# A change to a kernel

A Trainium2 kernel in raw Bass. Each change is traced through the code before it is run; then its result is given, and at the end why.

## The inputs

The reference program's inputs, by name, type and shape:

~~~text
L0_attn_a_x: float32 [8, 512, 128]
L0_attn_a_w_qkv: float32 [384, 128]
L0_attn_a_b_qkv: float32 [384]
L0_attn_a_w_out: float32 [128, 128]
L0_attn_a_b_out: float32 [128]
L0_attn_b_Wq: float32 [128, 128]
L0_attn_b_Wk: float32 [128, 128]
L0_attn_b_Wv: float32 [128, 128]
L0_attn_b_Wo: float32 [128, 128]
L0_ffn_w_gate: int32 [384, 128]
L0_ffn_w_up: int32 [384, 128]
L0_ffn_w_down: int32 [128, 384]
~~~

## The kernel

This version passes the check below. Parts that the changes do not touch are left out, as marked.

~~~python
import math
from contextlib import ExitStack
import concourse.bass as bass
from concourse import mybir
ALU = mybir.AluOpType
ACT = mybir.ActivationFunctionType
F32 = mybir.dt.float32
BF16 = mybir.dt.bfloat16
I32 = mybir.dt.int32
AX_X = mybir.AxisListType.X
P = 128
EPS = 1e-5
NEG = -1e30
QSCALE = 8.0 ** -0.5
CLIP = 1e-8
LOG_CLIP = math.log(CLIP)
DMA = 16
def hybrid_block(nc, x, w_qkv, b_qkv, w_out, b_out, wq_b, wk_b, wv_b, wo_b, w_gate, w_up, w_down, out):
    B, T, D = x.shape
    H, HD = 16, D // 16
    NT = T // P
    FC = w_gate.shape[0] // P
    RATIO = min(8, max(1, T // 64))
    L = T // RATIO
    GPT = P // RATIO
    HH = min(128, int(T * 0.1))
    NK = L + HH
    assert D == P and T == 512 and NK <= P
    Q_PART = (0, 0, 1, 1, 0, 2)
    K_PART = (0, 1, 0, 1, 2, 0)
    NPAIR = len(Q_PART)
    AL = 4
    A_SC = AL + NPAIR * HD
    A_MX = A_SC + 3
    B_SC = NPAIR * HD
    B_MX = B_SC + 3
    HF = P // 2
    H2 = H // 2
    FIRST_TILES = (((0, None),), ((1, None),), ((0, 3), (0, 1)), ((1, 3), (1, 1)), ((0, 2), (1, 2)))
    NF = len(FIRST_TILES)
    TILES = (((0, 0),), ((1, 0), (3, T - P)), ((2, 0),))
    WIDTH = (T, T, T - 2 * P)
    SHARE = (1, 1, 2)
    with ExitStack() as ctx:
        def sb(name, shape, dt=F32):
            return ctx.enter_context(nc.sbuf_tensor(name, shape, dt))
        def sem(name):
            return ctx.enter_context(nc.semaphore(name))
        bank = [ctx.enter_context(nc.psum_tensor(f"bank{i}", [P, 512], F32)) for i in range(8)]
# ... lines 50 to 84 left out
        XN = (0, 1, 1, 1)
        qf = sb("qf", [P, 2, T])
        rest = sb("rest", [P, 2, T])
        part = sb("part", [P, 2, 3, T], BF16)
# ... lines 89 to 129 left out
        NE = 8
        E = setup[:, :].rearrange("p (n t) -> p n t", n=NE)
        alibi = setup[0:1, 22 * P:].bitcast(BF16).rearrange("p (a t) -> p a t", a=AL + 1)
        NS = 4
# ... lines 134 to 136 left out
        Z = [sb(f"Z{s}", [P, H, NT]) for s in range(2)]
# ... lines 138 to 160 left out
        part_dram = [nc.dram_tensor(f"part_dram{s}", [B, P, 2, 3, T], BF16, kind="Internal").ap() for s in range(2)]
        x2_dram = nc.dram_tensor("x2_dram", [B, T, D], F32, kind="Internal").ap()
        nm_dram = [nc.dram_tensor(f"nm_dram{s}", [B, H, 3, T], BF16, kind="Internal").ap() for s in range(2)]
        kcp_dram = nc.dram_tensor("kcp_dram", [B, P, 3, NK], BF16, kind="Internal").ap()
# ... lines 165 to 180 left out
        s_kd = sem("small_key_parts_in_dram")
        s_pd = [sem(f"parts_in_dram{s}") for s in range(2)]
        s_stack = [[sem(f"stacks_loaded{s}_half{f}") for f in range(2)] for s in range(2)]
        s_nd = [sem(f"maxima_in_dram{s}") for s in range(2)]
# ... lines 185 to 191 left out
        s_hi = [sem(f"high_and_mid_parts{s}") for s in range(2)]
        s_rest = [sem(f"rests_and_low_parts{s}") for s in range(2)]
        s_nm = sem("causal_maxima_joined")
        s_ma = [sem(f"maxima_act_parts{s}") for s in range(2)]
# ... lines 196 to 230 left out
        def stack_rows(st_, j, base):
            return st_[base + j * HD:base + (j + 1) * HD, :, :]
# ... lines 233 to 259 left out
                    sp.dma_start(kst[0][A_SC + r:A_SC + r + 1, :, :], ones_row).then_inc(s_rows, DMA)
                    sp.dma_start(kcst[B_SC + r:B_SC + r + 1, :, :],
                                 alibi[:, AL:AL + 1, 0:NK].broadcast_to([1, H, NK])).then_inc(s_rows, DMA)
            @block.gpsimd
            def _(pool):
                pool.memset(identf[:, :], 0.0)
                pool.memset(onesf[:, :], 1.0)
                pool.memset(maskw[:, :, :], 0.0)
                pool.memset(maskr[:, :, :], 0.0)
                pool.memset(tri[:, :], 1.0)
                pool.memset(neghalf[:, :], -0.5)
                pool.memset(eps[:, :], EPS)
                pool.memset(vA[:, :, :, :], 1.0)
                pool.memset(vsm[:, :, :], 1.0)
                pool.memset(alibi[:, AL:AL + 1, :], 1.0)
                pool.memset(group[:, :, :], 1.0).then_inc(s_const, 1)
                pool.wait_ge(s_const, 1)
                pool.affine_select(out=identf[:, :], in_=identf[:, :], compare_op=ALU.not_equal, fill=1.0, base=0,
                                   pattern=[[-1, P]], channel_multiplier=1)
                pool.affine_select(out=maskw[:, 0, 1:HF], in_=maskw[:, 0, 1:HF], compare_op=ALU.not_equal, fill=1.0,
                                   base=-1, pattern=[[-1, HF - 1]], channel_multiplier=1)
                pool.affine_select(out=maskw[:, 0, HF:P], in_=maskw[:, 0, HF:P], compare_op=ALU.not_equal, fill=1.0,
                                   base=0, pattern=[[0, HF]], channel_multiplier=1)
                pool.affine_select(out=maskw[:, 1, HF:P], in_=maskw[:, 1, HF:P], compare_op=ALU.not_equal, fill=1.0,
                                   base=0, pattern=[[-1, HF]], channel_multiplier=1)
                pool.affine_select(out=maskw[:, 2, 0:HF], in_=maskw[:, 2, 0:HF], compare_op=ALU.not_equal, fill=1.0,
                                   base=0, pattern=[[-1, HF]], channel_multiplier=1)
                pool.affine_select(out=maskw[:, 3, HF:P - 1], in_=maskw[:, 3, HF:P - 1], compare_op=ALU.not_equal,
                                   fill=1.0, base=0, pattern=[[-1, HF - 1]], channel_multiplier=1)
                pool.affine_select(out=maskw[:, 3, 0:HF], in_=maskw[:, 3, 0:HF], compare_op=ALU.not_equal, fill=1.0,
                                   base=1 - HF, pattern=[[0, HF]], channel_multiplier=1)
                pool.affine_select(out=maskr[:, 1, :], in_=maskr[:, 1, :], compare_op=ALU.is_ge, fill=NEG, base=0,
                                   pattern=[[1, HF]], channel_multiplier=-1)
                pool.affine_select(out=maskr[:, 2, :], in_=maskr[:, 2, :], compare_op=ALU.is_ge, fill=NEG, base=0,
                                   pattern=[[-1, HF]], channel_multiplier=1)
                pool.affine_select(out=maskr[:, 0, :], in_=maskr[:, 0, :], compare_op=ALU.is_ge, fill=NEG, base=0,
                                   pattern=[[1, HF]], channel_multiplier=-1)
                pool.affine_select(out=maskr[:, 3, :], in_=maskr[:, 3, :], compare_op=ALU.is_ge, fill=NEG, base=0,
                                   pattern=[[-1, HF]], channel_multiplier=1).then_inc(s_const, 1)
                pool.wait_ge(s_const, 2)
                pool.affine_select(out=maskr[:, 0, :], in_=maskr[:, 0, :], compare_op=ALU.not_equal, fill=NEG, base=0,
                                   pattern=[[0, HF]], channel_multiplier=1)
                pool.affine_select(out=maskr[:, 3, :], in_=maskr[:, 3, :], compare_op=ALU.not_equal, fill=NEG,
                                   base=1 - HF, pattern=[[0, HF]], channel_multiplier=1)
                pool.affine_select(out=tri[:, :], in_=tri[:, :], compare_op=ALU.is_gt, fill=0.0, base=0,
                                   pattern=[[-1, P]], channel_multiplier=1)
                pool.affine_select(out=group[:, :, :], in_=group[:, :, :], compare_op=ALU.is_ge, fill=0.0, base=0,
                                   pattern=[[P, NT], [-RATIO, L]], channel_multiplier=1).then_inc(s_const, 1)
                pool.wait_ge(s_const, 3)
                pool.affine_select(out=group[:, :, :], in_=group[:, :, :], compare_op=ALU.is_ge, fill=0.0,
                                   base=RATIO - 1, pattern=[[-P, NT], [RATIO, L]], channel_multiplier=-1)
                pool.iota(iota_i[:, :], pattern=[[1, HH]], base=0, channel_multiplier=0)
                pool.iota(alibi_i[:, 0, :], pattern=[[-256, T // 256], [0, 256]], base=0, channel_multiplier=0)
                pool.iota(alibi_i[:, 1, :], pattern=[[0, T // 256], [-1, 256]], base=0, channel_multiplier=0)
                pool.iota(alibi_i[:, 2, :], pattern=[[256, T // 256], [0, 256]], base=0, channel_multiplier=0)
                pool.iota(alibi_i[:, 3, :], pattern=[[0, T // 256], [1, 256]], base=0, channel_multiplier=0
                          ).then_inc(s_const, 1)
            @block.scalar
            def _(act):
                act.preload_act_table_set("natural_log_exp_and_others")
                for n, dst in enumerate((wqkvT[:, 0:P], wqkvT[:, P:2 * P], wqkvT[:, 2 * P:3 * P], woutT[:, :])):
                    act.wait_ge(s_wtr, n + 1)
                    act.activation(dst, bank[n][:, 0:P], ACT.Copy).then_inc(s_wev, 1)
                for i, w in enumerate((wgT, wuT, wdT)):
                    for c in range(FC):
                        n = 4 + i * FC + c
                        act.wait_ge(s_wtr, n + 1)
                        act.activation(w[:, c, :], bank[n % 8][:, 0:P], ACT.Copy).then_inc(s_wev, 1)
            @block.vector
            def _(dve):
                dve.memset(quads[:, :], 0.0).then_inc(s_cdve, 1)
                dve.wait_ge(s_cdve, 1)
                for q in range(NT):
                    last = dve.memset(quads[32 * q:32 * q + 1, :], 1.0)
                last.then_inc(s_cdve, 1)
                dve.wait_ge(s_const, 4)
                dve.tensor_copy(iota_f[:, :], iota_i[:, :]).then_inc(s_cdve, 1)
                dve.tensor_copy(alibi[:, 0:AL, :], alibi_i[:, :, :]).then_inc(s_cdve, 1)
                dve.wait_ge(s_w, 14 * DMA)
                dve.memset(bank[5][:, :], 0.0)
                dve.memset(bank[6][:, :], 0.0)
                dve.tensor_scalar(bqs[:, :], bqk[:, 0:1], QSCALE, None, ALU.mult).then_inc(s_cdve, 1)
                dve.tensor_scalar(wfp[:, :, :], wint[:, :, :], 1.0 / 127.0, None, ALU.mult).then_inc(s_wfp, 1)
            @block.tensor
            def _(pe):
                pe.wait_ge(s_const, 4)
                pe.wait_ge(s_w, 14 * DMA)
                for n in range(4):
                    pe.transpose(bank[n][:, 0:P], wload[:, n, :], identf[:, :]).then_inc(s_wtr, 1)
                pe.wait_ge(s_wfp, 1)
                for i in range(3):
                    for c in range(FC):
                        n = 4 + i * FC + c
                        if n >= 8:
                            pe.wait_ge(s_wev, n - 7)
                        pe.transpose(bank[n % 8][:, 0:P], wfp[:, i, c * P:(c + 1) * P], identf[:, :]).then_inc(s_wtr, 1)
                pe.wait_ge(s_wev, 4 + 3 * FC)
        RING = (bank[0], bank[1])
        INFL = bank[6]
        RN = len(RING)
        QROWS = 32
        HPQ = P // QROWS
        NG = H // HPQ
        NMAIN = NT * H
        INFL_LAG = 5
        LEAD = 1
        STT_LAG = 2
        N1 = NF * H2
        GANG = [(c, j) for c in range(3) for j in range(0, HPQ, SHARE[c])]
        G2 = len(GANG)
        N2 = G2 * NG
        CHUNK_END = [max(i for i, (e, _) in enumerate(GANG) if e == c) for c in range(3)]
        FIRST = 52
        FRONT = -1000
        HEAD_START = 10
        X_LOAD = FRONT - 62
        P_STATS = FRONT - 39
        P_TURN = FRONT - 34
        P_Q, P_K = FRONT - 32, FRONT - 28
        P_STORE = FRONT - 22
        P_HALF = (FRONT - 12, FRONT + 8)
        P_V = 24
        A1_AT = FRONT
        A_JOIN = (FRONT + 21, FRONT + 41)
        A_TMAX = (FRONT + 23, FRONT + 43)
        A_ROWS = (FRONT + 27, FRONT + 47)
        FRONT_END = FRONT + 60
        A2_AT = (31, 41, 51, 61)
        WEIGH = tuple(A2_AT[g] + (6, 10, 12)[c] for g in range(NG) for c in range(3))
        X_AGAIN = 47
        XBO = 58
        A_OUT, A_PROJ, A_STATS, A_LNT = 79, 82, 84, 89
        A_GATE, A_UP, A_DOWN = (91, 93, 95), (97, 99, 101), 104
        F_STATS, F_LNT = 106, 111
        F_Q, F_K, F_KTOK, F_VTOK = 113, 115, 117, 119
        F_STORE = 120
        F_HALF = (122, 130)
        C_SQ = (120, 122)
        C_N2 = 123
        C_NT = (137, 148)
        C_WT, C_KW, C_SUM = 170, 176, 180
        M_AT = 128
        M_END = M_AT + NMAIN
        R_COL, R_ROW, R_PICK = M_END + 6, M_END + 10, M_END + 17
        K_PARTS = R_PICK + 2
        K_LOAD = 221
        S_QLOAD = (223,) * (B - 1) + (M_END + 4,)
        V_PLACE = 228
        S1_AT = 232
        S_TMAX = 250
        S_ROWS = 254
        S2_AT = tuple(263 + 6 * g for g in range(NG))
        S_X2 = 292
        S_OUT, S_PROJ, S_STATS, S_LNT = 294, 300, 307, 313
        S_GATE, S_UP, S_DOWN = (315, 317, 319), (321, 323, 325), 328
        S_STORE = 330
        SLOTS = FIRST + NMAIN * (B - 1) + S_STORE + 2
        LATE = B - 3
        ALONE = ((0, 0), (1, 0), (2, 0), (3, B - 1))
        def slot(b, a):
            if a < FRONT_END:
                a -= FRONT + (0 if b else HEAD_START)
            elif b == B - 3 and a >= S2_AT[0]:
                a = S2_AT[0] + 2 + (a - S2_AT[0]) // 2 if a < S_OUT else a - 10
            elif b == B - 2 and V_PLACE - 4 <= a < S_OUT:
                a = (V_PLACE - 4 + (a - V_PLACE + 4) // 4 if a < S1_AT else V_PLACE - 2 + (a - S1_AT) // 2
                     if a < S_TMAX - 2 else a - 14 if a < S_ROWS + 1 else 241 + (a - S_ROWS) // 2 if a < S2_AT[0]
                     else 246 + (a - S2_AT[0]) // 2)
            elif b == B - 2 and a >= S_OUT:
                a -= 12
            return FIRST + NMAIN * b + a
        LEAVE = tuple(a + 13 for a in A2_AT), tuple(a + 7 for a in S2_AT)
        TURN = tuple(a + 15 for a in A2_AT), tuple(a + 9 for a in S2_AT)
        OUT_AT, PROJ_AT = (A_OUT, S_OUT), (A_PROJ, S_PROJ)
        GATE, UP, DOWN = (A_GATE, S_GATE), (A_UP, S_UP), (A_DOWN, S_DOWN)
        STATS, LN_TURN = (P_STATS, A_STATS, F_STATS, S_STATS), (P_TURN, A_LNT, F_LNT, S_LNT)
        uses = []
        def use(k, b, a, *name):
            uses.append(((slot(b, a), b, a), k, name))
        for b in range(B):
            for u in range(4):
                use(None, b, LN_TURN[u], "ln", u, b)
            for c in range(2):
                use(None, b, (P_Q, P_K)[c], "qk", 0, c, b)
                use(None, b, (F_Q, F_K)[c], "qk", 1, c, b)
                use(None, b, (F_KTOK, F_VTOK)[c], "tok", c, b)
                use(None, b, C_NT[c], "norm", c, b)
                use(None, b, A_TMAX[c], "tmax", 0, c, b)
            use(None, b, P_V, "v", b)
            use(None, b, S_TMAX, "tmax", 1, 0, b)
            for u in range(N1):
                use((3, 0)[u % 2] if b < 2 else 3, b, A1_AT + u, "a1", b, u)
            for u in range(N2):
                a = A2_AT[u // G2] + u % G2
                use((4, 1)[u % 2] if slot(b, a) < FIRST + M_AT - 4 else 4, b, a, "a2", b, u)
            for h in range(H):
                use((3, 4)[h % 2] if b >= LATE else 3, b, S1_AT + h, "s1", b, h)
                use((3, 4)[h % 2] if b >= LATE else 4, b, S2_AT[h // HPQ] + h % HPQ, "s2", b, h)
            for g in range(NG):
                use(5, b, WEIGH[3 * g], "heads", 0, g, b)
                use(5, b, S2_AT[g] + 6, "heads", 1, g, b)
            for k in range(2):
                for g in range(NG):
                    use(None, b, TURN[k][g], "turn", k, g, b)
                use(None, b, OUT_AT[k], "out", k, b)
                use(None, b, PROJ_AT[k], "proj", k, b)
                for c in range(FC):
                    use(None, b, GATE[k][c], "gate", k, c, b)
                    use(None, b, UP[k][c], "up", k, c, b)
                use(None, b, DOWN[k], "down", k, b)
            use(None, b, C_WT, "wt", b)
            use(None, b, C_SUM, "sum", b)
            use(None, b, R_COL, "col", b)
            use(None, b, R_ROW, "row", b)
            use(None, b, R_PICK, "pick", b)
        uses.sort(key=lambda e: e[0])
        place, when = {}, {}
        written = {k: 0 for k in range(8)}
        others = 0
        for moment, k, name in uses:
            if k is None:
                k = (7, 2)[others % 2]
                others += 1
            place[name] = (k, written[k])
            when[name] = moment
            written[k] += 1
        def at(*name):
            return place[name][0]
        def count(*name):
            return place[name][1] + 1
        def last_before(name_, *kinds):
            found = [name for moment, _, name in uses if moment < when[name_] and name[:len(name) - 1] in kinds]
            return found[-1] if found else None
        def ahead(b, mine, theirs):
            return sum((slot(v, theirs), v, theirs) < (slot(b, mine), b, mine) for v in range(B))
        def gang_tile(u):
            c, j = GANG[u % G2]
            return u // G2, c, range(j, j + SHARE[c])
        def half_heads(f):
            return slice(f * H2, (f + 1) * H2)
        def small_room(b, h):
            return pT[:, h % HPQ, 0:T] if b >= LATE and h // HPQ % 2 else p2[h % HPQ][:, :]
        steps_of = {g: [] for g in range(SLOTS + 1)}
        for b in range(B):
            for a in (*range(X_LOAD, FRONT_END), *range(P_V, S_STORE + 2)):
                if slot(b, a) >= 0:
                    steps_of[slot(b, a)].append((b, a))
        def own_slots(g):
            return sorted(steps_of[g])
        def main_tile(g):
            n = g - FIRST - M_AT
            return (n // NMAIN, n % NMAIN // NT, n % NT, n) if 0 <= n < NMAIN * B else None
        with nc.Block() as block:
            @block.sync
            def _(sp):
                def load_half(k, b, f, base):
                    src = part_dram[k][b]
                    for i, (stk, parts) in enumerate(((qst[k], Q_PART), (kst[k], K_PART))):
                        for j, pt in enumerate(parts):
                            sp.dma_start(stack_rows(stk, j, base)[:, half_heads(f), :],
                                         src[f * HF:(f + 1) * HF, i, pt, :].rearrange("(h d) t -> d h t", d=HD)
                                         ).then_inc(s_stack[k][f], DMA)
                for g in range(SLOTS):
                    for b, a in own_slots(g):
                        if a == X_LOAD and b:
                            sp.wait_ge(s_xn[0], 2 * b)
                            sp.dma_start(xs0[:, :, :], x[b].rearrange("(t p) d -> p t d", p=P)).then_inc(s_xin, DMA)
                        if a == P_STORE:
                            sp.wait_ge(s_hi[0], 4 * (b + 1))
                            sp.wait_ge(s_rest[0], 4 * (b + 1))
                            sp.dma_start(part_dram[0][b], part[:, :, :, :]).then_inc(s_pd[0], DMA)
                            sp.wait_ge(s_pd[0], DMA * (b + 1))
                        if a in P_HALF:
                            f = P_HALF.index(a)
                            if b:
                                other = "a2", b - 1, N2 // 2 * (f + 1) - 1
                                sp.wait_ge(s_full[at(*other)], count(*other))
                            load_half(0, b, f, AL)
                        if a in A_ROWS:
                            f = A_ROWS.index(a)
                            i = 2 * b + f
                            sp.wait_ge(s_mp[0], 2 * (i + 1))
                            sp.dma_start(nm_dram[0][b][half_heads(f)], nmp[0][0:H2, :, :]).then_inc(s_nd[0], DMA)
                            sp.wait_ge(s_nd[0], DMA * (i + 1))
                            sp.dma_start(qst[0][A_SC:A_SC + 3, half_heads(f), :],
# ... lines 545 to 555 left out
                        if a == F_STORE:
                            sp.wait_ge(s_hi[1], 4 * (b + 1))
                            sp.wait_ge(s_rest[1], 4 * (b + 1))
                            sp.dma_start(part_dram[1][b], part[:, :, :, :]).then_inc(s_pd[1], DMA)
                            sp.wait_ge(s_pd[1], DMA * (b + 1))
                        if a in F_HALF:
                            f = F_HALF.index(a)
# ... lines 563 to 589 left out
                                         ).then_inc(s_mrow[1], DMA)
                        if a == S_X2:
                            if b:
                                sp.wait_ge(s_out, DMA * b)
                            sp.wait_ge(s_x2st, DMA * (b + 1))
                            sp.dma_start(xs3[:, :, :], x2_dram[b].rearrange("(t p) d -> p t d", p=P)
                                         ).then_inc(s_x2ld, DMA)
                        if a == S_STORE:
                            sp.wait_ge(s_free[at("down", 1, b)], count("down", 1, b))
                            sp.dma_start(out[b].rearrange("(t p) d -> p t d", p=P), xs3[:, :, :]).then_inc(s_out, DMA)
                sp.wait_ge(s_out, DMA * B)
            @block.gpsimd
            def _(pool):
                def inverse_root(u, b):
                    pool.wait_ge(s_mv[u], b + 1)
                    pool.tensor_tensor(ve[u][:, :], mv[u][:, :, 1], eps[:, :], ALU.add).then_inc(s_ve[u], 1)
                    pool.wait_ge(s_ve[u], b + 1)
                    pool.tensor_tensor(rstd[u][:, :], ve[u][:, :], neghalf[:, :], ALU.pow).then_inc(s_rs[u], 1)
                def normalise(u, b, half):
                    pool.wait_ge(s_rs[u], b + 1)
                    other = last_before(("ln", u, b), *(("ln", v) for v in range(4)))
                    if half == 0 and other:
                        pool.wait_ge(s_full[at(*other)], count(*other))
                    for t in (2 * half, 2 * half + 1):
                        last = pool.tensor_scalar(xn[:, t, :], xs[u][:, t, :], mv[u][:, t, 0:1], rstd[u][:, t:t + 1],
                                                  ALU.subtract, ALU.mult)
                    last.then_inc(s_xn[u], 1)
                def rest_of(k, c, b):
                    pool.wait_ge(s_hi[k], 4 * b + 2 * c + 1)
                    pool.tensor_tensor(rest[:, c, :], qf[:, c, :], part[:, c, 0, :], ALU.subtract
                                       ).then_inc(s_rest[k], 1)
                def low_of(k, c, b):
                    pool.wait_ge(s_hi[k], 4 * b + 2 * c + 2)
                    pool.tensor_tensor(part[:, c, 2, :], rest[:, c, :], part[:, c, 1, :], ALU.subtract
                                       ).then_inc(s_rest[k], 1)
                def max_rest(k, i, rows):
                    pool.wait_ge(s_ma[k], 2 * i + 1)
                    pool.tensor_tensor(nmr[0:rows, :], nmf[0:rows, :], nmp[k][0:rows, 0, :], ALU.subtract
                                       ).then_inc(s_mp[k], 1)
                def max_low(k, i, rows):
                    pool.wait_ge(s_ma[k], 2 * i + 2)
                    pool.tensor_tensor(nmp[k][0:rows, 2, :], nmr[0:rows, :], nmp[k][0:rows, 1, :], ALU.subtract
                                       ).then_inc(s_mp[k], 1)
                for g in range(SLOTS):
                    m = main_tile(g)
                    if m:
                        mb, h, t, n = m
                        pool.wait_ge(s_bz, n + 1)
                        pool.tensor_tensor(thr[mb % 2][:, h, t:t + 1], nmB[mb % 2][:, h, t:t + 1],
                                           lnZ[mb % 2][:, h, t:t + 1], ALU.subtract).then_inc(s_bt, 1)
                    for b, a in own_slots(g):
                        for u in range(4):
                            if a == STATS[u] + 1:
                                inverse_root(u, b)
                            for half in range(2):
                                if a == STATS[u] + 2 + half and (u, b) not in ALONE:
                                    normalise(u, b, half)
                        for k in range(2):
                            for c in range(2):
                                if a == ((P_Q, P_K), (F_Q, F_K))[k][c] + 4:
                                    low_of(k, c, b)
                            for c in range(2):
                                if a == ((P_Q, P_K), (F_Q, F_K))[k][c] + 2:
                                    rest_of(k, c, b)
                        for c in range(2):
                            if a == C_SQ[c]:
                                pool.wait_ge(s_free[at("tok", c, b)], count("tok", c, b))
                                pool.tensor_tensor(kw[:, c, :, :], ktok[b % 2][:, c, :, :], ktok[b % 2][:, c, :, :],
                                                   ALU.mult).then_inc(s_sq, 1)
                        for k in range(2):
                            for c in range(FC):
                                if a == GATE[k][c] + 4:
                                    pool.wait_ge(s_sg[k], FC * b + c + 1)
                                    pool.wait_ge(s_free[at("gate", k, c, b)], count("gate", k, c, b))
                                    pool.tensor_tensor(gated[:, c, :], gated[:, c, :], sigm[:, c, :], ALU.mult
                                                       ).then_inc(s_sil[k], 1)
                        for half in range(2):
                            if a == XBO + half:
                                pool.wait_ge(s_xres, DMA * (b + 1))
                                for t in (2 * half, 2 * half + 1):
                                    last = pool.tensor_tensor(xs1[:, t, :], xs1[:, t, :], bo[:, :], ALU.add)
                                last.then_inc(s_xbo, 1)
                        for f in range(2):
                            if a == A_TMAX[f] + 2:
                                max_rest(0, 2 * b + f, H2)
                            if a == A_TMAX[f] + 4:
                                max_low(0, 2 * b + f, H2)
                        if a == K_PARTS + 1:
                            pool.wait_ge(s_ka, 2 * b + 1)
                            pool.tensor_tensor(krest[:, :], kcat[b % 2][:, :], kcp[:, 0, :], ALU.subtract
                                               ).then_inc(s_kp, 1)
                        if a == K_PARTS + 3:
                            pool.wait_ge(s_ka, 2 * b + 2)
                            pool.tensor_tensor(kcp[:, 2, :], krest[:, :], kcp[:, 1, :], ALU.subtract).then_inc(s_kp, 1)
                        if a == S_TMAX + 2:
                            max_rest(1, b, H)
                        if a == S_TMAX + 4:
                            max_low(1, b, H)
            @block.scalar
            def _(act):
                def out_of(dst, src, *name):
                    act.wait_ge(s_full[at(*name)], count(*name))
                    act.activation(dst, src, ACT.Copy).then_inc(s_free[at(*name)], 1)
                def turned(u, b):
                    kinds = (("v",),) if u == 0 else (("up", 0, FC - 1), ("tok", 1), ("up", 1, FC - 1))
                    other = last_before(("ln", u, b), *kinds)
                    if other:
                        act.wait_ge(s_full[at(*other)], count(*other))
                    out_of(xnT[XN[u]][:, :], bank[at("ln", u, b)][:, :], "ln", u, b)
                def qk(k, c, b):
                    bk = at("qk", k, c, b)
                    act.wait_ge(s_full[bk], count("qk", k, c, b))
                    mine, theirs = ((P_Q, F_Q), (F_Q, P_Q))[k]
                    if c == 0 and ahead(b, mine, theirs):
                        act.wait_ge(s_rest[1 - k], 4 * ahead(b, mine, theirs))
                    if k == 0:
                        act.activation(qf[:, c, :], bank[bk][:, :], ACT.Identity,
                                       bias=bqk[:, 1:2] if c else bqs[:, 0:1], scale=1.0 if c else QSCALE
                                       ).then_inc(s_free[bk], 1)
                    else:
                        act.activation(qf[:, c, :], bank[bk][:, :], ACT.Copy, scale=1.0 if c else QSCALE
                                       ).then_inc(s_free[bk], 1)
                    act.wait_ge(s_free[bk], count("qk", k, c, b))
                    if c == 0 and ahead(b, mine, theirs):
                        act.wait_ge(s_pd[1 - k], DMA * ahead(b, mine, theirs))
                    act.activation(part[:, c, 0, :], qf[:, c, :], ACT.Copy).then_inc(s_hi[k], 1)
                def mid(k, c, b):
                    act.wait_ge(s_rest[k], 4 * b + 2 * c + 1)
                    act.activation(part[:, c, 1, :], rest[:, c, :], ACT.Copy).then_inc(s_hi[k], 1)
                def max_high(k, f, b, rows):
                    bk, i = at("tmax", k, f, b), b if k else 2 * b + f
                    act.wait_ge(s_full[bk], count("tmax", k, f, b))
                    mine = S_TMAX if k else A_TMAX[f]
                    causal = i if k == 0 else sum(ahead(b, mine, theirs) for theirs in A_TMAX)
                    small = i if k else ahead(b, mine, S_TMAX)
                    if causal:
                        act.wait_ge(s_mp[0], 2 * causal)
                    if small:
                        act.wait_ge(s_mp[1], 2 * small)
                    if i:
                        act.wait_ge(s_nd[k], DMA * i)
                    act.activation(nmf[0:rows, :], bank[bk][0:rows, :], ACT.Copy).then_inc(s_free[bk], 1)
                    act.wait_ge(s_free[bk], count("tmax", k, f, b))
                    act.activation(nmp[k][0:rows, 0, :], nmf[0:rows, :], ACT.Copy).then_inc(s_ma[k], 1)
                def max_mid(k, i, rows):
                    act.wait_ge(s_mp[k], 2 * i + 1)
                    act.activation(nmp[k][0:rows, 1, :], nmr[0:rows, :], ACT.Copy).then_inc(s_ma[k], 1)
                def leave(k, g, b):
                    act.wait_ge(s_pv[k], NG * b + g + 1 if k else 3 * (NG * b + g + 1))
                    other = last_before(("turn", k, g, b), *(("turn", v, j) for v in range(2) for j in range(NG)))
                    if other:
                        act.wait_ge(s_full[at(*other)], count(*other))
                    act.activation(ov[:, :], bank[5][:, :], ACT.Copy).then_inc(s_free[5], 1)
                def minus_gate(k, c, b):
                    act.wait_ge(s_free[at("gate", k, c, b)], count("gate", k, c, b))
                    act.activation(sigm[:, c, :], gated[:, c, :], ACT.Exp, scale=-1.0).then_inc(s_eg[k], 1)
                def sigmoid(k, c, b):
                    act.wait_ge(s_eg[k], FC * b + c + 1)
                    act.activation(sigm[:, c, :], sigm[:, c, :], ACT.Ln, bias=onesf[:, 0:1]).then_inc(s_lg[k], 1)
                    act.wait_ge(s_lg[k], FC * b + c + 1)
                    act.activation(sigm[:, c, :], sigm[:, c, :], ACT.Exp, scale=-1.0).then_inc(s_sg[k], 1)
                for g in range(SLOTS):
                    now = own_slots(g)
                    for b, a in now:
                        for u in range(N2):
                            if a == A2_AT[u // G2] + u % G2 + 1:
                                gang, c, js = gang_tile(u)
                                if NG * b + gang:
                                    act.wait_ge(s_pv[0], 3 * (NG * b + gang - 1) + c + 1)
                                bk = at("a2", b, u)
                                act.wait_ge(s_full[bk], count("a2", b, u))
                                act.activation(pT[:, js[0]:js[0] + len(js), c * T:c * T + WIDTH[c]],
                                               bank[bk][:, :].rearrange("p (j q) -> p j q", j=len(js)),
                                               ACT.Exp).then_inc(s_free[bk], 1)
                        for h in range(H):
                            if a == S2_AT[h // HPQ] + h % HPQ + 1:
                                gone = NG * b + (max(0, h // HPQ - 1) if b >= LATE else h // HPQ)
                                if gone:
                                    act.wait_ge(s_pv[1], gone)
                                if b == LATE and h == HPQ:
                                    act.wait_ge(s_pv[0], 3 * NG * B)
                                bk = at("s2", b, h)
                                act.wait_ge(s_full[bk], count("s2", b, h))
                                act.activation(small_room(b, h)[0:NK, :], bank[bk][0:NK, :], ACT.Exp
                                               ).then_inc(s_free[bk], 1)
                        for k in range(2):
                            for j in range(NG):
                                if a == LEAVE[k][j]:
                                    leave(k, j, b)
                    m = main_tile(g)
                    if m:
                        mb, h, t, n = m
                        act.wait_ge(s_bm, n + 1)
                        if n >= NE:
                            act.wait_ge(s_bn, n - NE + 1)
                            act.wait_ge(s_bi, (n - NE) // NT + 1)
                        act.activation(E[:, n % NE, :], negs[n % NS][:, :], ACT.Exp, scale=-1.0,
                                       bias=nmB[mb % 2][:, h, t:t + 1],
                                       accum_out=Z[mb % 2][:, h, t:t + 1]).then_inc(s_be, 1)
                        act.wait_ge(s_be, n + 1)
                        act.activation(lnZ[mb % 2][:, h, t:t + 1], Z[mb % 2][:, h, t:t + 1], ACT.Ln, scale=CLIP
                                       ).then_inc(s_bz, 1)
                    for b, a in now:
                        for u in range(4):
                            if a == LN_TURN[u] + 1:
                                turned(u, b)
                        for k in range(2):
                            for c in range(2):
                                if a == ((P_Q, P_K), (F_Q, F_K))[k][c] + 3:
                                    mid(k, c, b)
                            for c in range(2):
                                if a == ((P_Q, P_K), (F_Q, F_K))[k][c] + 1:
                                    qk(k, c, b)
                        for f in range(2):
                            if a == A_TMAX[f] + 1:
                                max_high(0, f, b, H2)
                            if a == A_TMAX[f] + 3:
                                max_mid(0, 2 * b + f, H2)
                        if a == S_TMAX + 1:
                            max_high(1, 0, b, H)
                        if a == S_TMAX + 3:
                            max_mid(1, b, H)
                        for k in range(2):
                            if a == OUT_AT[k] + 1:
                                other = last_before(("out", k, b), ("proj", 0), ("proj", 1))
                                if other:
                                    act.wait_ge(s_full[at(*other)], count(*other))
                                out_of(oT[:, :], bank[at("out", k, b)][:, :], "out", k, b)
                            for c in range(FC):
                                if a == GATE[k][c] + 2:
                                    minus_gate(k, c, b)
# ... lines 821 to 866 left out
            def _(dve):
                def stats(u, b):
                    for t in range(NT):
                        last = dve.bn_stats(st[u][:, t, :], xs[u][:, t, :])
                    last.then_inc(s_st[u], 1)
                    dve.wait_ge(s_st[u], b + 1)
                    for t in range(NT):
                        last = dve.bn_aggr(mv[u][:, t, :], st[u][:, t, :])
                    last.then_inc(s_mv[u], 1)
                def normalise(u, b):
                    dve.wait_ge(s_rs[u], b + 1)
                    other = last_before(("ln", u, b), *(("ln", v) for v in range(4)))
                    if other:
                        dve.wait_ge(s_full[at(*other)], count(*other))
                    for t in range(NT):
                        last = dve.tensor_scalar(xn[:, t, :], xs[u][:, t, :], mv[u][:, t, 0:1], rstd[u][:, t:t + 1],
                                                 ALU.subtract, ALU.mult)
                    last.then_inc(s_xn[u], 2)
                def causal_maxima(b, u):
# ... lines 886 to 889 left out
                    if blocks[0][1] is None:
                        last = dve.tensor_reduce(nm[0][:, :, h], bank[bk][:, :].rearrange("p (t k) -> p t k", t=NT), AX_X,
                                                 ALU.max, negate=True)
                    elif blocks[0][1] == blocks[1][1]:
                        last = dve.tensor_reduce(nml[:, 2, h:h + 2], bank[bk][:, :].rearrange("p (j k) -> p j k", j=2), AX_X,
                                                 ALU.max, negate=True)
# ... lines 896 to 899 left out
                def small_maxima(b, h):
                    bk = at("s1", b, h)
                    dve.wait_ge(s_full[bk], count("s1", b, h))
                    dve.tensor_reduce(nm[1][:, :, h], bank[bk][:, 0:NT * NK].rearrange("p (t k) -> p t k", t=NT), AX_X,
                                      ALU.max, negate=True).then_inc(s_free[bk], 1)
                def norm_four(k, g, b):
# ... lines 906 to 913 left out
                    other = last_before(("turn", k, g, b), ("out", 0), ("out", 1))
                    if g == 0 and other:
                        dve.wait_ge(s_full[at(*other)], count(*other))
                    dve.tensor_tensor(
# ... lines 918 to 921 left out
                def residual(dst, *name):
                    bk = at(*name)
                    dve.wait_ge(s_full[bk], count(*name))
                    dve.tensor_tensor(dst[:, :, :].rearrange("p t d -> p (t d)"), bank[bk][:, :],
                                      dst[:, :, :].rearrange("p t d -> p (t d)"), ALU.add).then_inc(s_free[bk], 1)
                def gate(k, c, b):
                    bk = at("gate", k, c, b)
                    dve.wait_ge(s_full[bk], count("gate", k, c, b))
                    other = last_before(("gate", k, c, b), ("down", 0), ("down", 1))
                    if c == 0 and other:
                        dve.wait_ge(s_full[at(*other)], count(*other))
                    dve.tensor_scalar(gated[:, c, :], bank[bk][:, :], -85.0, None, ALU.max).then_inc(s_free[bk], 1)
                def hidden(k, c, b):
                    bk = at("up", k, c, b)
                    dve.wait_ge(s_full[bk], count("up", k, c, b))
                    dve.wait_ge(s_sil[k], FC * b + c + 1)
                    dve.tensor_tensor(gated[:, c, :], bank[bk][:, :], gated[:, c, :], ALU.mult).then_inc(s_free[bk], 1)
                def entropy(mb, h, t, n):
                    if n:
                        dve.wait_ge(s_bn, n)
                    dve.wait_ge(s_bt, n + 1)
                    dve.scalar_tensor_tensor(out=junk[:, :], in0=negs[n % NS][:, :], scalar=thr[mb % 2][:, h, t:t + 1],
                                             in1=E[:, n % NE, :], op0=ALU.min, op1=ALU.mult,
                                             accum_out=acc[mb % 2][:, h, t:t + 1]).then_inc(s_bn, 1)
# ... lines 946 to 959 left out
                def importance(b):
                    bk = at("col", b)
                    dve.wait_ge(s_full[bk], count("col", b))
                    dve.wait_ge(s_imp, 4 * (b + 1))
                    dve.tensor_tensor(imp[:, :], own[:, :], bank[bk][:, 0:NT], ALU.add).then_inc(s_free[bk], 1)
                def diagonals(b):
                    dve.wait_ge(s_free[at("col", b)], count("col", b))
                    for t in range(NT):
                        last = dve.tensor_scalar(diag[:, t, :], identf[:, :], imp[:, t:t + 1], None, ALU.mult)
                    last.then_inc(s_dg, 1)
# ... lines 970 to 985 left out
                def select(b):
                    dve.wait_ge(s_free[at("row", b)], count("row", b))
                    dve.tensor_tensor(rank2[:, :], cnt[:, 0, :], cnt[:, 1, :], ALU.add).then_inc(s_cnt, 1)
                    dve.wait_ge(s_cnt, 2 * b + 1)
                    dve.tensor_tensor(rank[:, :], rank2[:, :], cnt[:, 2, :], ALU.add).then_inc(s_cnt, 1)
                    dve.wait_ge(s_cnt, 2 * b + 2)
                    for t in range(NT):
                        last = dve.tensor_scalar(sel[:, t, :], iota_f[:, :], rank[:, t:t + 1], None, ALU.is_equal)
                    last.then_inc(s_sel, 1)
                def picked(b):
                    bk = at("pick", b)
                    dve.wait_ge(s_full[bk], count("pick", b))
                    dve.tensor_copy(kcat[b % 2][:, L:NK], bank[bk][:, 0:HH])
                    dve.tensor_copy(vcat[b % 2][L:NK, :, :], bank[bk][L:NK, P:2 * P].rearrange("p (h d) -> p h d", d=HD)
                                    ).then_inc(s_free[bk], 1)
                def norms(b):
                    dve.wait_ge(s_root, 2 * (b + 1))
                    dve.reciprocal(nrec[:, :, :, :], nroot[:, :, :, :]).then_inc(s_newton, 1)
                    dve.wait_ge(s_newton, 2 * b + 1)
                    dve.scalar_tensor_tensor(out=nquot[:, :, :, :], in0=n2[:, :, :, :], scalar=0.5,
                                             in1=nrec[:, :, :, :], op0=ALU.mult, op1=ALU.mult).then_inc(s_newton, 1)
                    dve.wait_ge(s_newton, 2 * b + 2)
                    dve.scalar_tensor_tensor(out=nrm[:, :, :, :], in0=nroot[:, :, :, :], scalar=0.5,
                                             in1=nquot[:, :, :, :], op0=ALU.mult, op1=ALU.add).then_inc(s_nrm, 1)
# ... lines 1010 to 1024 left out
                for g in range(SLOTS + 1):
# ... lines 1026 to 1047 left out
                    before = main_tile(g - 1)
                    if before and before[2] == NT - 1:
                        mb, h, t, n = before
                        dve.wait_ge(s_be, n + 1)
                        dve.reciprocal(rz[mb % 2][:, h, :], Z[mb % 2][:, h, :]).then_inc(s_brz, 1)
                    for b, a in now:
# ... lines 1054 to 1076 left out
                        for u in range(4):
                            if a == STATS[u]:
                                stats(u, b)
                            if a == STATS[u] + 2 and (u, b) in ALONE:
                                normalise(u, b)
                        if a == P_V + 1:
                            bk = at("v", b)
                            dve.wait_ge(s_full[bk], count("v", b))
# ... lines 1085 to 1137 left out
            def _(pe):
                def claim(*name):
                    k, before = place[name]
                    if before:
                        pe.wait_ge(s_free[k], before)
                    return bank[k]
                def ln(u, b):
                    ps = claim("ln", u, b)
                    pe.wait_ge(s_xn[u], 2 * (b + 1))
                    for t in range(NT):
                        last = pe.transpose(ps[:, t * P:(t + 1) * P], xn[:, t, :], identf[:, :])
                    last.then_inc(s_full[at("ln", u, b)], 1)
                def tokens_by(w, u, *name):
                    ps = claim(*name)
                    for t in range(NT):
                        last = pe.matmul(ps[:, t * P:(t + 1) * P], xnT[XN[u]][:, t * P:(t + 1) * P], w,
                                         start=True, stop=True)
                    last.then_inc(s_full[at(*name)], 1)
                def features_by(w, u, *name):
                    ps = claim(*name)
                    pe.wait_ge(s_free[at("ln", u, name[-1])], count("ln", u, name[-1]))
                    pe.matmul(ps[:, :], w, xnT[XN[u]][:, :], start=True, stop=True).then_inc(s_full[at(*name)], 1)
                def causal_scores(b, u):
                    ps = claim("a1", b, u)
                    if b == 0 and u == 0:
                        pe.wait_ge(s_rows, (2 * AL + 6) * DMA)
                    if u in (0, N1 // 2):
# ... lines 1165 to 1183 left out
                def transpose_max(k, f, b, heads):
                    ps = claim("tmax", k, f, b)
                    for t in range(NT):
                        last = pe.transpose(ps[0:heads.stop - heads.start, t * P:(t + 1) * P], nm[k][:, t, heads],
                                            identf[:, :])
                    last.then_inc(s_full[at("tmax", k, f, b)], 1)
# ... lines 1190 to 1224 left out
                def turn_heads(k, g, b):
                    ps = claim("turn", k, g, b)
                    pe.wait_ge(s_free[5], count("heads", k, g, b))
                    for t in range(NT):
                        last = pe.transpose(ps[:, t * P:(t + 1) * P], ov[:, t * P:(t + 1) * P], identf[:, :])
                    last.then_inc(s_full[at("turn", k, g, b)], 1)
                def small_weigh(b, g):
                    claim("heads", 1, g, b)
                    end = "s2", b, HPQ * g + HPQ - 1
                    pe.wait_ge(s_free[at(*end)], count(*end))
                    if g == 0:
                        pe.wait_ge(s_vs, b + 1)
                    for j in range(HPQ):
                        last = pe.matmul(bank[5][QROWS * j:QROWS * j + HD + 1, :], vsm[0:NK, HPQ * g + j, :],
                                         small_room(b, HPQ * g + j)[0:NK, :], start=True, stop=True)
                    last.then_inc(s_pv[1], 1)
                def full_scores(mb, h, t, n):
                    if n >= RN:
                        pe.wait_ge(s_bm, n - RN + 1)
                    else:
                        pe.wait_ge(s_free[n], written[n])
                    if t == 0 and h % H2 == 0:
                        pe.wait_ge(s_stack[1][h // H2], 2 * NPAIR * DMA * (mb + 1))
                    pe.matmul(RING[n % RN][:, :], qst[1][0:B_SC, h, t * P:(t + 1) * P],
                              kst[1][0:B_SC, h, :], start=True, stop=True).then_inc(s_bs, 1)
                def influence(mb, h):
                    if h == 0 and mb:
                        pe.wait_ge(s_icp, mb)
                    pe.wait_ge(s_brz, H * mb + h + 1)
                    for t in range(NT):
                        last = pe.matmul(INFL[QROWS * t:QROWS * t + 1, :], rz[mb % 2][:, h, t:t + 1],
                                         E[:, (NT * h + t) % NE, :], start=(h == 0), stop=(h == H - 1))
                    last.then_inc(s_bi, 1)
                def transpose_out(k, b):
                    ps = claim("out", k, b)
                    pe.wait_ge(s_free[at("turn", k, NG - 1, b)], count("turn", k, NG - 1, b))
                    for t in range(NT):
                        last = pe.transpose(ps[:, t * P:(t + 1) * P], o[:, t, :], identf[:, :])
                    last.then_inc(s_full[at("out", k, b)], 1)
                def project_out(k, b, w):
                    ps = claim("proj", k, b)
                    pe.wait_ge(s_free[at("out", k, b)], count("out", k, b))
                    for t in range(NT):
                        last = pe.matmul(ps[:, t * P:(t + 1) * P], oT[:, t * P:(t + 1) * P], w, start=True, stop=True)
                    last.then_inc(s_full[at("proj", k, b)], 1)
                def down(k, b):
                    ps = claim("down", k, b)
                    pe.wait_ge(s_free[at("up", k, FC - 1, b)], count("up", k, FC - 1, b))
                    for t in range(NT):
                        for c in range(FC):
                            last = pe.matmul(ps[:, t * P:(t + 1) * P], gated[:, c, t * P:(t + 1) * P],
                                             wdT[:, c, :], start=(c == 0), stop=(c == FC - 1))
                    last.then_inc(s_full[at("down", k, b)], 1)
                def small_scores(b, h):
                    ps = claim("s1", b, h)
                    if h == 0:
                        pe.wait_ge(s_kc, NPAIR * DMA * (b + 1))
                        pe.wait_ge(s_qsm, NPAIR * DMA * (b + 1))
                    for t in range(NT):
                        last = pe.matmul(ps[:, t * NK:(t + 1) * NK], qsm[0:B_SC, h, t * P:(t + 1) * P],
                                         kcst[0:B_SC, h, :], start=True, stop=True)
                    last.then_inc(s_full[at("s1", b, h)], 1)
                def small_minus_max(b, h):
                    ps = claim("s2", b, h)
                    if h == 0:
                        pe.wait_ge(s_mrow[1], DMA * (b + 1))
                    pe.matmul(ps[0:NK, :], kcst[0:B_MX, h, :], qsm[0:B_MX, h, :], start=True, stop=True
                              ).then_inc(s_full[at("s2", b, h)], 1)
# ... lines 1293 to 1307 left out
                for g in range(SLOTS):
# ... lines 1309 to 1312 left out
                    for b, a in now:
# ... lines 1314 to 1316 left out
                        for c in range(2):
# ... lines 1318 to 1321 left out
                            if a == (F_KTOK, F_VTOK)[c]:
                                tokens_by(wqb[:, 1 + c, :], 2, "tok", c, b)
                        if a == P_V:
                            tokens_by(wqkvT[:, 2 * P:3 * P], 0, "v", b)
                        if a in A_TMAX:
# ... lines 1327 to 1389 left out
                    n = g - FIRST - M_AT - INFL_LAG
                    if n >= 0 and n % NT == 0 and n // NMAIN < B:
                        influence(n // NMAIN, n % NMAIN // NT)
                    for b, a in now:
# ... lines 1394 to 1411 left out
_INS = ['L0_attn_a_x', 'L0_attn_a_w_qkv', 'L0_attn_a_b_qkv', 'L0_attn_a_w_out', 'L0_attn_a_b_out',
        'L0_attn_b_Wq', 'L0_attn_b_Wk', 'L0_attn_b_Wv', 'L0_attn_b_Wo',
        'L0_ffn_w_gate', 'L0_ffn_w_up', 'L0_ffn_w_down']
_OUTS = [((8, 512, 128), 'float32')]
def kernel(**inputs):
# ... lines 1417 to 1422 left out
    for name in _INS:
        a = _np.ascontiguousarray(inputs[name])
        arrays[f"in_{name}_dram"] = a
        args.append(nc.dram_tensor(f"in_{name}_dram", a.shape, _mybir.dt.from_np(a.dtype), kind="ExternalInput").ap())
    for i, (shape, dtype) in enumerate(_OUTS):
        dt = _mybir.dt.from_np(_np.dtype(dtype))
        args.append(nc.dram_tensor(f"out_{i}_dram", shape, dt, kind="ExternalOutput").ap())
# ... lines 1430 to 1434 left out
~~~

## The check

Each version is built for the chip and then run in the instruction-level simulator with its race detector on. The run must end, and the outputs must be finite and agree with the reference within bounds. A version can fail by a data race, a semaphore race, a deadlock, NaN or inf, wrong values, a read of memory that it has not written, or a refusal by the build. The simulator fills memory that was never written with NaN and refuses most reads of bytes that still belong to an earlier tile.

## Change 1, to the kernel above

~~~diff
--- before.py
+++ after.py
@@ -372,7 +372,7 @@
         FIRST = 52
         FRONT = -1000
         HEAD_START = 10
-        X_LOAD = FRONT - 62
+        X_LOAD = FRONT - 43
         P_STATS = FRONT - 39
         P_TURN = FRONT - 34
         P_Q, P_K = FRONT - 32, FRONT - 28
@@ -415,9 +415,15 @@
         S_STORE = 330
         SLOTS = FIRST + NMAIN * (B - 1) + S_STORE + 2
         LATE = B - 3
-        ALONE = ((0, 0), (1, 0), (2, 0), (3, B - 1))
+        ALONE = ((0, 0), (0, 1), (1, 0), (2, 0), (3, B - 1))
         def slot(b, a):
-            if a < FRONT_END:
+            if b == 0 and P_V <= a <= P_V + 1:
+                a -= 58
+            elif b == 1 and a < P_STORE:
+                a -= FRONT + 56
+            elif b == 1 and a < P_HALF[0]:
+                a -= FRONT + 35
+            elif a < FRONT_END:
                 a -= FRONT + (0 if b else HEAD_START)
             elif b == B - 3 and a >= S2_AT[0]:
                 a = S2_AT[0] + 2 + (a - S2_AT[0]) // 2 if a < S_OUT else a - 10
@@ -425,8 +431,6 @@
                 a = (V_PLACE - 4 + (a - V_PLACE + 4) // 4 if a < S1_AT else V_PLACE - 2 + (a - S1_AT) // 2
                      if a < S_TMAX - 2 else a - 14 if a < S_ROWS + 1 else 241 + (a - S_ROWS) // 2 if a < S2_AT[0]
                      else 246 + (a - S2_AT[0]) // 2)
-            elif b == B - 2 and a >= S_OUT:
-                a -= 12
             return FIRST + NMAIN * b + a
         LEAVE = tuple(a + 13 for a in A2_AT), tuple(a + 7 for a in S2_AT)
         TURN = tuple(a + 15 for a in A2_AT), tuple(a + 9 for a in S2_AT)
~~~

### Trace

1. Hunks in diff order.
 - `X_LOAD = FRONT - 43`: was `FRONT - 62`. It sets the slot of the `xs0` load on sync, semaphores `s_xn[0]` and `s_xin`, and the lower end of the step range.
 - `ALONE` gains `(0, 1)`: normalisation u=0 of b=1 moves from gpsimd (two halves) to vector (`normalise`). Touches `xn`, `xs[0]`, `mv[0]`, `rstd[0]`, `s_xn[0]`.
 - `slot`: for b=0, P_V and P_V+1 move down; for b=1, steps below P_STORE and steps from P_STORE to P_HALF[0] move. Touches `part`, `qf`, `rest`, `xn`, `xnT[0]`, `vA`, banks 7 and 2, `s_hi[0]`, `s_rest[0]`, `s_pd[0]`.
 - The removed branch delays b=6 steps from S_OUT on by 12 slots: `o`, `oT`, `gated`, `sigm`, `xs3`, banks 7 and 2.

2. Slots by hand. B=8, NMAIN=64, FIRST=52. For b=0 the front gives slot = a+1042: P_STATS 3, P_TURN 8, P_Q 10, P_K 14, P_STORE 20, P_HALF 30 and 50, A1 from 42. P_V is 52+24-58 = 18 and its drain is at 19 (formerly 76 and 77). For b=1 below P_STORE, slot = 116+a+944 = a+1060: X_LOAD 17, P_STATS 21, P_TURN 26, P_Q 28, P_K 32. P_STORE of b=1 is 116-1022+965 = 59, P_HALF[0] is 104. Formerly b=1 had X_LOAD 54, P_STATS 77, P_Q 84, P_STORE 94. For b=2 P_Q is 148. The X_LOAD change leaves b=0 at slot -1, skipped by `slot(b, a) >= 0`, and its load is guarded by `and b`, so nothing is lost there.

3. Can the `xs0` load at slot 17 overwrite data in use? Sync does `sp.wait_ge(s_xn[0], 2 * b)` = 2, given by vector's normalise(0,0) at slot 5 with `last.then_inc(s_xn[u], 2)`. Stats of b=0 come earlier on vector and have been waited for through `s_st`. Sync issues this load before it blocks at slot 20. Ordered.

4. Does the new `ALONE` pair count properly? Gpsimd skips both halves through `(u, b) not in ALONE`; vector adds 2, so `s_xn[0]` reaches 4, the value that `ln(0,1)` awaits. `xn` is protected by the wait on `last_before` = ("ln",0,0). `mv[0]` rewritten by bn_aggr(0,1) was last read by gpsimd before `s_rs`, which vector awaited, and by vector itself. Same-queue reuse on vector is also behind `s_st`. No fault.

5. Is `v` of b=0 at slot 18 early for its operand? `turned(0,0)` is at slot 9, and `features_by` for qk waits for that evacuation on PE before slot 18; the Trainium skill says MATMULs start and complete in program order. `xnT[0]` is rewritten by `turned(0,1)` at slot 27 behind `last_before(... ("v",))`, which now finds ("v", 0) and waits its `s_full`. Earlier qk matmuls precede it on PE. That access is ordered.

6. Banks: the sort gives ln(0,0) bank 7, qk c0 bank 2, qk c1 bank 7, v bank 2, ln(0,1) bank 7, qk(0,0,1) bank 2, and so on; `claim` uses counts from the same sorted list. The drain of v on vector is at slot 19, before the stats at 21, so bank 2 comes free. No cycle shows here.

7. `qf` and `rest`: at slot 29 ACT writes `qf[:, 0, :]` for b=1. Has gpsimd finished reading b=0's? ACT's `mid(0, 1, 0)` waited `s_rest[0]` >= 3, which counts both rest_of instructions of b=0 as complete, so `qf` is safe. `rest` is rewritten by gpsimd at slot 30 only after `s_hi[0]` >= 5, which follows ACT's b=0 reads. Also safe.

8. `part`: who reads it for b=0 and when? Sync at slot 20 issues `sp.dma_start(part_dram[0][b], part[:, :, :, :]).then_inc(s_pd[0], DMA)`, then waits `s_pd[0]` >= 16. Only sync waits there. ACT at slot 29 reaches `act.activation(part[:, c, 0, :], qf[:, c, :], ACT.Copy)` for b=1, into the same single buffer. What holds ACT back? Its guard is `if c == 0 and ahead(b, mine, theirs): act.wait_ge(s_pd[1 - k], ...)`. For k=0, b=1, mine=P_Q at slot 28 and theirs=F_Q; F_Q of b=0 is 52+113 = 165. `ahead` = 0, so neither guard is emitted; and even when emitted it names `s_pd[1]`, the other kind. Nothing direct waits for `s_pd[0]`.

9. Could the order be transitive? ACT's write follows `s_full` of qk(0,0,1). PE got there through `ln(0,1)`, through `s_xn[0]` = 4 from vector, through `s_rs[0]` from gpsimd, through stats of `xs0`, whose load was issued at slot 17, before the store at 20. Bank 2 freedom comes from v's drain at 19. `qf` freedom comes from `s_rest[0]`, whose increments precede the store. None of these descends from `s_pd[0]` = 16. Sync's first act after that wait is `load_half` at slot 30, incrementing `s_stack[0][0]`; PE consumes the stacks in a1 from slot 42. That is after the write.

10. Why was it ordered earlier? With b=1's qk on ACT at slot 85, ACT had passed `max_high(0, 0, 0)` at slot 52-1000+23+990+1 = 66, waiting for the tmax transpose, which depends on the a1 maxima and so on loaded stacks, which sync issues after the `s_pd[0]` wait. The move to slot 29 takes the write in front of that chain. b=2 at slot 148 still lies behind such chains. The same exposure covers the mid part (ACT, slot 31) and the low part (gpsimd, slot 32), both into `part`.

11. Is the DMA completion itself needed? The store reads `part` asynchronously, and the Trainium skill's DMA page says only the full semaphore increment shows the transfer is done. Slots are issue order per engine, not time, so nine slots of distance order nothing.

12. The b=6 tail: S_OUT now 730, S_STORE 766. b=7's S_X2 is at 792 and waits `s_out`; b=7's S2 turns begin at 772, after b=6's out at 730. `xnT[1]` and `gated` are guarded by `last_before`. No fault found. Lines of weigh and causal_scores are partly left out, and the part hazard does not rest on them. The remaining unseen ACT and PE lines would need an `s_pd[0]`-descended wait before slot 29 to close it, and the printed code has nothing b=0 could do there between 20 and 28.

13. Forecast: the write of `part[:, 0, 0, :]` for b=1 by ACT is unordered with the b=0 store's read of `part`. It is met first, early in the run, and holds on every schedule for a race detector. No deadlock precedes it.

Verdict before the run: it fails with a data race (chance of passing: 9 in 100).

### Result

The version failed with a data race.

~~~text
RaceCondition: Single-core race (core 0)
WRITE(part) without proper synchronization with prior op READ(part) that updates parts_in_dram0 to 16, but this WRITE only waited on parts_in_dram0 >= 0. The prior op is SDMA packets on HWDGE queue of SP (qSPDynamicHW) engines 0,1,2,3,4,5,6,7,8,9,10,11,12,13,14,15 (#30 on engine 0).
Prior Instruction I-237 :  SP DMACopy wait:S[rests_and_low_parts0]>=4 out=[dt.bfloat16@part_dram0_set:[[3072, 128], [1, 3072]]] in=[dt.bfloat16@part_set:[[3072, 128], [1, 3072]]] queue=qSPDynamicHW mode=Copy oob_is_err=True cce_op=AluOpType.bypass single_packet=False ant_dge_precooked=True  update:S[parts_in_dram0]+=16
Current Instruction I-2884 : ACT Activation wait:S[bank2_uses_read]>=3 out=[dt.bfloat16@part_set:[[3072, 128], [1, 512]]] in=[dt.float32@qf_set:[[1024, 128], [1, 512]], 0, 1, 0] func=ActivationFunctionType.Copy  update:S[high_and_mid_parts0]++1
~~~

## Trying a fix

Step 8 found it: I-2884, ACT's high-part write into `part` for b=1, never waits for I-237, the b=0 store that raises `parts_in_dram0` to 16. The guard names only `s_pd[1 - k]`. A repair must add a same-kind wait before `part` is overwritten.

~~~diff
--- before.py
+++ after.py
@@ -717,4 +717,6 @@
                     if c == 0 and ahead(b, mine, theirs):
                         act.wait_ge(s_pd[1 - k], DMA * ahead(b, mine, theirs))
+                    if c == 0 and b:
+                        act.wait_ge(s_pd[k], DMA * b)
                     act.activation(part[:, c, 0, :], qf[:, c, :], ACT.Copy).then_inc(s_hi[k], 1)
                 def mid(k, c, b):
~~~

For b=1 ACT waits for 16 before its first write; mid parts follow on ACT, and low parts follow through `s_hi`. The store at slot 20 needs only b=0 increments, the last from gpsimd at slot 18, so the wait at slot 29 closes no cycle. The next store needs this batch's parts, so no uncounted increment races. The remaining risk is a second fault in left-out lines, around the early drain of v or the later b=6 tail. Chance of passing: 87 in 100.

The patched version passed the check.

The pass confirms that a wait on the store's own full count, placed before the high-part write, orders `part`; it was not run on a chip. The patch cures the fault and keeps every move of change 1. The overlap that it removes, of a kind's store with the next batch's part writes of that kind into the one `part` buffer, was the fault itself; the copy into `qf` still goes first. No run tested the other hunks alone. The try's words that a repair must add a same-kind wait are too strict: a second `part` buffer, or leaving b=1's part writes behind the old chain, could order the bytes too, though no run tried the first and the second takes back part of the change.

## Why change 1 failed

The rule that decides the case comes from the DMA page of the Trainium skill: only the full completion increment shows that a transfer is done. ACT's `s_rest[0]` wait orders its write after b=0's arithmetic, not after the store's read. Before the change these lines were likely protected by ACT's `max_high(0, 0, 0)` at slot 66, behind scores built from stacks loaded after the store. On a chip the store could therefore pick up b=1 bytes; how often is not run.

The trace in hindsight. The forecast was right. Steps 8 and 9 decided it, the first on the direct guard and the second on the indirect path. Slots 20, 28, 29, 59, 66, 104 and 148 recount, as does bank 2's order. Step 10's account of the old protection, and step 9's words on where PE consumes the stacks, lean on left-out lines. The failing result settles the high-part pair only. The mid and low writes that step 10 adds are covered in the patched version: mid follows on ACT's queue, and low waits on `s_hi[0]`. Its pass also bears out, in the simulator only, the steps that found no fault in the `ALONE`, P_V and b=6 moves.

To carry over. When a change moves a write earlier, check for each buffer that an asynchronous DMA reads that the write is still ordered after that DMA's read, for example by a direct wait on its full count or by a chain that starts from such a wait, since the old order may have come only through a long chain that the move now passes.
